# A change to a kernel

A Trainium2 kernel in raw Bass. Each change is traced through the code before it is run; then its result is given, and at the end why.

## The inputs

From the reference program:

~~~python
kernel_name = 'mk_macaron_d1_jaxref_r4_99d15d'
~~~

The reference program's inputs, by name, type and shape:

~~~text
L0_attn_x: float32 [8, 512, 256]
L0_attn_Wq: float32 [256, 256]
L0_attn_Wk: float32 [256, 256]
L0_attn_Wv: float32 [256, 512]
L0_attn_Wg: float32 [256, 512]
L0_attn_Wgk: float32 [256, 4]
L0_attn_bgk: float32 [4]
L0_attn_Wo: float32 [512, 256]
L0_attn_gnorm_w: float32 [128]
L0_ffn_router_w: float32 [256, 8]
L0_ffn_router_b: float32 [8]
L0_ffn_sw1: float32 [256, 512]
L0_ffn_sb1: float32 [512]
L0_ffn_sw2: float32 [512, 256]
L0_ffn_sb2: float32 [256]
L0_ffn_rw1: float32 [8, 256, 512]
L0_ffn_rb1: float32 [8, 512]
L0_ffn_rw2: float32 [8, 512, 256]
L0_ffn_rb2: float32 [8, 256]
~~~

## The kernel

This version passes the check below. Parts that the changes do not touch are left out, as marked.

~~~python
from contextlib import ExitStack
import numpy as np
import concourse.bass as bass
from concourse import mybir
# ... lines 5 to 10 stand in the diff
T = 4096
D = 256
TILES = T // P
GT = 4
G = TILES // GT
GN = GT * P
KD = D // P
H = 512
KH = H // P
E = 8
# ... lines 21 to 27 stand in the diff
JOBS = FULL + HALVES
# ... lines 29 to 35 stand in the diff
        self.cycle, self.at = cycle + at // CYCLE, at % CYCLE
        self.half = self.at == CYCLE - 1
        self.number = CYCLE * self.cycle + self.at
        self.tiles = GT // 2 if self.half else GT
# ... lines 40 to 45 stand in the diff
    for at in range(first, CYCLE):
        run(Job(0, at))
    with eng.Fori(1, HALVES - 1) as cycle:
        for at in range(CYCLE):
            run(Job(cycle, at))
    for at in range((HALVES - 1) * CYCLE, last):
        run(Job(0, at))
# ... lines 53 to 55 left out
NH, DK, DV = 4, 64, 128
WALL = 2 * NH * DK + 2 * NH * DV
GLN = 16.0
NEVER = -1e4
def wait_apart(eng, k, sem, value):
    eng.wait_ge(sem, value)
# ... lines 62 to 76 stand in the diff
        ps = ctx.enter_context(nc.psum_tensor("const_ps", [P, 512], F32))
        sb2 = ctx.enter_context(nc.sbuf_tensor("sb2_rows", [P, D], F32))
        all_ones = ctx.enter_context(nc.sbuf_tensor("all_ones", [P, E, E], F32))
        block = ctx.enter_context(nc.Block())
        x_rows = dram["x"].rearrange("b n d -> (b n) d").rearrange("(t p) d -> p t d", p=P)
        @block.sync
        def _(sp):
            for g in range(4):
# ... lines 85 to 91 stand in the diff
            act.dma_start(b1_rows[KH:NX * KH, :],
                          dram["rb1"].rearrange("e (c p) -> (e c) p", p=P)).then_inc(small_in, 16)
# ... lines 94 to 96 left out
            act.dma_start(sb2[:, :], dram["sb2"].rearrange("(o d) -> o d", o=1).to_broadcast([P, D])).then_inc(small_in, 16)
            act.wait_ge(small_in, 80)
        @block.gpsimd
# ... lines 100 to 109 stand in the diff
                      allow_small_or_imprecise_dtypes=True).then_inc(zeroed, 1)
            pool.iota(k.expert_numbers[:, :], pattern=[[1, E]], base=0, channel_multiplier=0,
                      allow_small_or_imprecise_dtypes=True).then_inc(zeroed, 1)
            pool.memset(k.pair_numbers[:, :], float(JOBS)).then_inc(zeroed, 1)
            pool.memset(k.is_full[:, :], 0.0).then_inc(zeroed, 1)
            cycles = HALVES * CYCLE
            def by_cycle(numbers):
                return numbers[:, 0:cycles].rearrange("p (c a) -> p c a", a=CYCLE)
            pool.wait_ge(zeroed, 9)
            for numbers, start in ((k.pair_numbers, 0), (k.single_numbers, HALVES)):
                pool.iota(by_cycle(numbers)[:, :, 0:CYCLE - 1], pattern=[[CYCLE - 1, HALVES], [1, CYCLE - 1]], base=start,
                          channel_multiplier=0, allow_small_or_imprecise_dtypes=True)
                pool.iota(numbers[:, cycles:JOBS], pattern=[[1, JOBS - cycles]], base=start + HALVES * (CYCLE - 1),
                          channel_multiplier=0, allow_small_or_imprecise_dtypes=True)
# ... lines 124 to 132 stand in the diff
            pool.affine_select(out=k.lower[:, :, :], in_=all_ones[:, :, :], compare_op=ALU.is_ge, fill=0.0, base=-1,
                               pattern=[[1, E], [-1, E]], channel_multiplier=0).then_inc(built, 1)
            pool.affine_select(out=k.ident[:, :], in_=k.ident[:, :], compare_op=ALU.not_equal, fill=1.0,
                               base=0, pattern=[[-1, P]], channel_multiplier=1).then_inc(built, 1)
        @block.tensor
        def _(pe):
            pe.wait_ge(built, 3)
            pe.wait_ge(small_in, 80)
            pe.transpose(ps[:, 0:NX * KH], b1_rows[:, :], k.ident[0:NX * KH, 0:NX * KH]).then_inc(turned, 1)
        @block.vector
        def _(dve):
            dve.wait_ge(turned, 1)
            dve.tensor_copy(k.b1[:, :, :], ps[:, 0:NX * KH].rearrange("p (x c) -> p x c", x=NX)).then_inc(built, 1)
            dve.tensor_scalar(k.half_sb2[:, :], sb2[:, :], 0.5, None, ALU.mult).then_inc(built, 1)
class Weights:
    def __init__(self, nc, ctx, name):
        def sb(n, shape, dt=F32):
            return ctx.enter_context(nc.sbuf_tensor(f"{name}_{n}", shape, dt))
        def sem(n):
            return nc.alloc_semaphore(f"{name}_{n}")
# ... lines 153 to 172 left out
def ffn(nc, k, dram, w, name):
    with ExitStack() as ctx:
        def sem(n):
            return nc.alloc_semaphore(f"{name}_{n}")
        def sb(n, shape, dt=F32):
            return ctx.enter_context(nc.sbuf_tensor(f"{name}_{n}", shape, dt))
        h32 = sb("h32", [P, KH, GN])
# ... lines 180 to 192 stand in the diff
        def area(buf, at, *shape):
            n = int(np.prod(shape))
            flat = buf[:, at:at + n]
            if len(shape) == 1:
                return flat
            names = ["a", "b", "c"][:len(shape)]
            return flat.rearrange(f"p ({' '.join(names)}) -> p {' '.join(names)}", **dict(zip(names, shape)))
        xn = [area(b, 0, GT, D) for b in early_bufs[0:2]]
        xT32 = [area(b, 0, KD, GN) for b in early_bufs[2:4]]
        TE = TILES * E
        logits, chosen, best, next_best = (area(early_bufs[0], n * TE, TILES, E) for n in range(4))
# ... lines 204 to 210 stand in the diff
        var_eps = sb("var_eps", [P, 2, GT])
        rstd = sb("rstd", [P, 2, GT])
# ... lines 213 to 224 left out
        passed_by = owned
        slot_f = sb("slot_f", [P, TOP, TILES])
# ... lines 227 to 254 stand in the diff
            def rsqrt(g, p):
                wait_apart(pool, k, agg_done, g + 1)
                pool.tensor_scalar(var_eps[:, p, :], mean_var[:, p, :, 1], EPS, None, ALU.add).then_inc(eps_done, 1)
                pool.wait_ge(eps_done, g + 1)
                pool.tensor_tensor(rstd[:, p, :], var_eps[:, p, :], k.neg_half[:, 0:GT], ALU.pow).then_inc(rstd_done, 1)
            with pool.Fori(0, G // 2) as j:
                rsqrt(2 * j, 0)
# ... lines 262 to 283 stand in the diff
                    pool.indirect_dma_start(dram["slot_y"], bass.IndirectOffsetOnAxis(ap=out_ids[:, t:t + 1], axis=0),
                                            rows_out[:, t, :], None).then_inc(rows_stored, 16)
# ... lines 286 to 307 stand in the diff
                sp.wait_ge(w.w1_split, j + 1)
                sp.dma_start(w.w1_in[:, :, :], one(w1_dram, e)).then_inc(w.w1_loaded, 16)
            def load_w2(j, e):
                sp.wait_ge(w.w2_split, j + 1)
                sp.dma_start(w.w2_in[:, :, :], one(w2_dram, e)).then_inc(w.w2_loaded, 16)
            def expert_of(j):
                return sp.value_load(k.job_expert[0:1, bass.ds(j, 1)], min_val=0, max_val=E - 1)
            sp.wait_ge(tables_ready, 1)
# ... lines 316 to 326 left out
        def _(act):
            def copy(g, p, reuse):
                act.wait_ge(x_turned, g + 1)
# ... lines 330 to 332 left out
                for kd in range(KD):
                    last = act.activation(xT32[p][:, kd, :], hid_ps[:, 2 * p + kd, :], ACT.Copy)
# ... lines 335 to 341 stand in the diff
            w.w2_high(act, 0)
            with act.Fori(1, G // 2 - 1) as j:
# ... lines 344 to 349 left out
            def w1_high(n, i):
                act.wait_ge(hid_done, KH * i)
# ... lines 352 to 361 left out
            def high(i, reuse, width=GN):
                for c in range(KH):
                    act.wait_ge(gelu_done, KH * i + c + 1)
                    if reuse and c < KH - 1:
                        act.wait_ge(chunk_used, (KH - 1) * (i - 1) + c + 1)
                    elif reuse:
                        act.wait_ge(out_done, GT * i)
                    act.activation(h_hi[:, c, 0:width], h32[:, c, 0:width], ACT.Copy).then_inc(h_hi_done, 1)
            def job_high(j, i):
                act.wait_ge(turned, j.number + 1)
                act.wait_ge(hid_done, KH * i)
                for kd in range(KD):
                    last = act.activation(jobT_hi[:, kd, 0:j.width], turn_ps[:, kd, 0:j.width], ACT.Copy)
# ... lines 375 to 395 stand in the diff
            high(0, False)
            with act.Fori(1, G - 1) as g:
                hidden(shared_bias, g, True)
                high(g, True)
            hidden(shared_bias, G - 1, True)
# ... lines 401 to 410 stand in the diff
                for t in range(GT):
                    last = dve.bn_stats(stats[:, p, t, :], k.x[:, GT * g + t, :])
                last.then_inc(stats_done, 1)
            def aggregate(g, p):
                wait_apart(dve, k, stats_done, g + 1)
# ... lines 416 to 425 stand in the diff
                                             rstd[:, p, t:t + 1], ALU.subtract, ALU.mult)
                last.then_inc(xn_done, 1)
            def x_low(g, p):
                dve.wait_ge(hi_done, g + 1)
# ... lines 430 to 437 stand in the diff
                for c in range(KH):
                    dve.wait_ge(h_hi_done, KH * i + c + 1)
                    dve.tensor_tensor(h_lo[:, c, 0:width], h32[:, c, 0:width], h_hi[:, c, 0:width].bitcast(F32),
                                      ALU.subtract).then_inc(h_split, 1)
            def job_low(j):
                dve.wait_ge(jobT_hi_done, j.number + 1)
                width = j.width
                dve.tensor_tensor(jobT_lo[:, :, 0:width], turn_ps[:, :, 0:width], jobT_hi[:, :, 0:width].bitcast(F32),
                                  ALU.subtract).then_inc(job_split, 1)
            def base(g):
                xg = k.x[:, bass.ds(GT * g, GT), :]
                dve.tensor_tensor(xg, xg, k.half_sb2[:, :].unsqueeze(1).to_broadcast([P, GT, D]), ALU.add).then_inc(based, 1)
            def add(g):
                dve.wait_ge(based, g + 1)
                for a in range(GT // 2):
                    dve.wait_ge(out_done, GT * g + 2 * a + 2)
                    xt = k.x[:, bass.ds(GT * g + 2 * a, 2), :]
                    dve.scalar_tensor_tensor(out=xt, in0=out_ps[:, a, :].rearrange("p (t d) -> p t d", t=2), scalar=0.5,
                                             in1=xt, op0=ALU.mult, op1=ALU.add).then_inc(out_taken, 2)
            def take(j, reuse):
                dve.wait_ge(b2_loaded, 16 * j.number + 16)
# ... lines 459 to 476 stand in the diff
            statistics(1, 1)
# ... lines 478 to 498 stand in the diff
            def link(ins):
                links[0] += 1
# ... lines 501 to 507 stand in the diff
            dve.tensor_tensor(probs[:, :, :], logits[:, :, :], top[:, :].unsqueeze(2).to_broadcast([P, TILES, E]),
                              ALU.subtract).then_inc(exp_in, 1)
# ... lines 510 to 526 left out
            a, step = 0, 1
            while step < TILES:
# ... lines 529 to 531 left out
                a, step = 1 - a, 2 * step
# ... lines 533 to 561 left out
            link(dve.tensor_tensor(picked[:, 0, :, :], picked[:, 0, :, :], by_tile(single_slot[:, :]), ALU.mult))
            link(dve.tensor_tensor(slot[:, :, :], slot[:, :, :], picked[:, 0, :, :], ALU.add))
# ... lines 564 to 573 stand in the diff
            link(dve.tensor_tensor(probs[:, :, :], probs[:, :, :], total[:, :].unsqueeze(2).to_broadcast([P, TILES, E]),
                                   ALU.mult))
            dve.wait_ge(chosen_done, 1)
# ... lines 577 to 596 left out
            link(dve.tensor_tensor(owned[:, :, :], owner[:, :].unsqueeze(2).to_broadcast([P, JOBS, E]),
                                   k.expert_numbers[:, :].unsqueeze(1).to_broadcast([P, JOBS, E]), ALU.is_equal))
            link(dve.tensor_tensor(owned_b1[:, :, :, :], owned[:, :, :].unsqueeze(2).to_broadcast([P, JOBS, KH, E]),
# ... lines 600 to 617 stand in the diff
            def job_and_take(j):
                job(j)
# ... lines 620 to 634 left out
        def _(pe):
# ... lines 636 to 660 left out
            def first(xs, i, start, width=GN):
                for c in range(KH):
                    if not start:
                        pe.wait_ge(gelu_done, KH * i + c + 1 - HB)
                    passes = [(w1, xs(n, kd), kd) for kd in range(KD) for w1, n in ((w.w1_hi, 0), (w.w1_hi, 1), (w.w1_lo, 0))]
                    for n, (w1, x, kd) in enumerate(passes):
                        last = pe.matmul(hid_ps[:, c % HB, 0:width], w1[:, kd, c * P:(c + 1) * P], x,
                                         start=(n == 0), stop=(n == len(passes) - 1))
                    last.then_inc(hid_done, 1)
            def second(i, reuse, tiles=GT):
                for c in range(KH):
                    pe.wait_ge(h_split, KH * i + c + 1)
                    for t in range(tiles):
                        if reuse and c == 0:
                            pe.wait_ge(out_taken, GT * (i - 1) + (t + 1 if tiles == GT else GT))
                        for n, (h, w2) in enumerate(((h_hi, w.w2_hi), (h_hi, w.w2_lo), (h_lo, w.w2_hi))):
                            last = pe.matmul(out_ps[:, t // 2, (t % 2) * D:(t % 2 + 1) * D], h[:, c, t * P:(t + 1) * P], w2[:, c, :],
                                             start=(c == 0 and n == 0 and t % 2 == 0), stop=(c == KH - 1 and n == 2), skip_group_check=True)
                        if c == KH - 1:
                            last.then_inc(out_done, GT // tiles)
                    if c < KH - 1:
                        last.then_inc(chunk_used, 1)
            def group(g):
                return lambda n, kd: (k.xT_hi, k.xT_lo)[n][:, kd, bass.ds(g * GN, GN)]
# ... lines 685 to 694 stand in the diff
                    for t in range(j.tiles):
                        last = pe.transpose(turn_ps[:, kd, t * P:(t + 1) * P], rows_in[:, t, kd * P:(kd + 1) * P], k.ident[:, :])
                last.then_inc(turned, 1)
            def job_first(j):
                pe.wait_ge(w.w1_split, j.number + 2)
                pe.wait_ge(job_split, j.number + 1)
                first(job_rows(j.width), G + j.number, False, j.width)
            def job_second(j):
                pe.wait_ge(w.w2_split, j.number + 2)
                second(G + j.number, True, j.tiles)
            def job(j):
                job_first(j)
                turn(j.ahead(1), True)
                job_second(j.ahead(-1))
            pe.wait_ge(w.w1_split, 1)
            pe.wait_ge(lo_done, G)
            first(group(0), 0, True)
            pe.wait_ge(chosen_done, 1)
            for n, tri in enumerate((k.earlier, k.ones)):
# ... lines 714 to 723 stand in the diff
            job_first(Job(0, 0))
            turn(Job(0, 1), True)
# ... lines 726 to 730 left out
def combine(nc, k, dram, name, stores):
    R = 4
    with ExitStack() as ctx:
# ... lines 734 to 740 left out
        out_rows = dram["out"].rearrange("b n d -> (b n) d").rearrange("(g t p) d -> g p t d", t=GT, p=P)
# ... lines 742 to 776 left out
def attention(nc, k, dram):
    with ExitStack() as ctx:
        def sem(n):
            return ctx.enter_context(nc.semaphore(f"attn_{n}"))
        def sb(n, shape, dt=F32):
            return ctx.enter_context(nc.sbuf_tensor(f"attn_{n}", shape, dt))
        def bank(n):
            return ctx.enter_context(nc.psum_tensor(f"attn_{n}_ps", [P, 512], F32))
# ... lines 785 to 798 left out
        xn = sb("xn", [P, GT, D])
# ... lines 800 to 843 left out
        xn_done, turned, copied, hi_done, split_done = (sem("xn_done"), sem("turned"), sem("copied"), sem("hi_done"),
# ... lines 845 to 880 left out
        def _(sp):
            y_rows = dram["slot_y"][0:TOP * T].rearrange("(g t p a) d -> g p t a d", t=GT, p=P, a=TOP)
            def load_outputs(b, reuse):
                if reuse:
                    sp.wait_ge(both_added, b)
# ... lines 886 to 888 left out
            for n, (name, width) in enumerate((("Wq", 256), ("Wk", 256), ("Wv", 512), ("Wg", 512))):
                at = (0, 256, 512, 1024)[n]
                sp.dma_start(w_in[:, :, at:at + width], dram[name].rearrange("(k p) n -> p k n", p=P)).then_inc(w_in_in[n // 2], 16)
            sp.dma_start(wo_in[:, :, :], dram["Wo"].rearrange("(h p) d -> p h d", p=P)).then_inc(loaded, 16)
            sp.dma_start(gnorm[:, :], dram["gnorm_w"].rearrange("(p o) -> p o", o=1)).then_inc(loaded, 16)
            sp.dma_start(wgk[:, :, :], dram["Wgk"].rearrange("(k p) h -> p k h", p=P)).then_inc(loaded, 16)
# ... lines 895 to 901 stand in the diff
            pool.memset(causal[:, :], 0.0).then_inc(const_made, 1)
            pool.memset(q_pad[:, :, :, :], 0.0).then_inc(const_made, 1)
            pool.memset(state[:, :, :, :], 0.0).then_inc(const_made, 1)
            pool.wait_ge(const_made, 3)
            pool.affine_select(out=upto[:, :], in_=k.ones[:, :], compare_op=ALU.is_ge, fill=0.0, base=0,
                               pattern=[[1, P]], channel_multiplier=-1).then_inc(const_ready, 1)
            pool.affine_select(out=causal[:, :], in_=causal[:, :], compare_op=ALU.is_ge, fill=NEVER, base=0,
                               pattern=[[1, P]], channel_multiplier=-1).then_inc(const_ready, 1)
            pool.wait_ge(const_ready, 2)
            def norm_rsqrt(b):
                wait_apart(pool, k, agg_done, b + 1)
                pool.tensor_scalar(var_eps[:, :], mean_var[:, :, 1], EPS, None, ALU.add).then_inc(eps_done, 1)
# ... lines 914 to 954 left out
        def _(dve):
# ... lines 956 to 976 left out
            def scale(b, reuse):
                if reuse:
                    dve.wait_ge(turned, b)
                dve.wait_ge(rstd_done, b + 1)
                for t in range(GT):
                    last = dve.tensor_scalar(xn[:, t, :], k.x[:, GT * b + t, :], mean_var[:, t, 0:1], rstd[:, t:t + 1],
                                             ALU.subtract, ALU.mult)
                last.then_inc(xn_done, 1)
# ... lines 985 to 1077 left out
            def gate_out(b, c):
# ... lines 1079 to 1082 left out
                for h in range(NH):
                    cols = slice(h * DV, (h + 1) * DV)
# ... lines 1085 to 1245 left out
        def _(pe):
# ... lines 1247 to 1310 left out
            def mid(b, c):
# ... lines 1312 to 1324 left out
                for a in range(2):
# ... lines 1326 to 1329 left out
                    for h in (2 * a, 2 * a + 1):
                        cols = slice(h * DV, (h + 1) * DV)
# ... lines 1332 to 1380 left out
def store(nc, k, dram):
    with ExitStack() as ctx:
        stored = ctx.enter_context(nc.semaphore("stored"))
        block = ctx.enter_context(nc.Block())
        rows = dram["out"].rearrange("b n d -> (b n) d").rearrange("(t p) d -> p t d", p=P)
        @block.sync
        def _(sp):
            for g in range(4):
                sp.dma_start(rows[:, 8 * g:8 * g + 8, :], k.x[:, 8 * g:8 * g + 8, :]).then_inc(stored, 16)
            sp.wait_ge(stored, 64)
def macaron(nc, dram, parts=("ffn1", "attn", "ffn2")):
    k = Core()
    with ExitStack() as ctx:
        def sb(n, shape, dt=F32):
            return ctx.enter_context(nc.sbuf_tensor(n, shape, dt))
# ... lines 1396 to 1398 left out
        k.router_w = sb("router_w", [P, KD, E])
        k.router_b = sb("router_b", [P, E])
# ... lines 1401 to 1410 stand in the diff
        k.expert_numbers = sb("expert_numbers", [P, E])
# ... lines 1412 to 1422 stand in the diff
        k.ffns = 0
        constants(nc, k, dram)
        for part in parts:
            if part == "attn":
                attention(nc, k, dram)
# ... lines 1428 to 1434 stand in the diff
                    k.ffns += 1
                    ffn(nc, k, dram, w, part)
                if part == parts[-1]:
# ... lines 1438 to 1445 left out
def kernel(**inputs):
# ... lines 1447 to 1451 left out
    arrays, dram = {}, {}
    for name, short in _INS.items():
        a = _np.ascontiguousarray(inputs[name])
        arrays[f"in_{short}"] = a
        dram[short] = nc.dram_tensor(f"in_{short}", a.shape, _mybir.dt.from_np(a.dtype), kind="ExternalInput").ap()
    shape = inputs["L0_attn_x"].shape
    dram["out"] = nc.dram_tensor("out_x", shape, _mybir.dt.float32, kind="ExternalOutput").ap()
# ... lines 1459 to 1461 left out
~~~

## The check

Each version is built for the chip and then run in the instruction-level simulator with its race detector on. The run must end, and the outputs must be finite and agree with the reference within bounds. A version can fail by a data race, a semaphore race, a deadlock, NaN or inf, wrong values, a read of memory that it has not written, or a refusal by the build. The simulator fills memory that was never written with NaN and refuses most reads of bytes that still belong to an earlier tile. The race detector takes semaphore waits and drains, with what follows from them, as order. Queue order serves between TensorE's matmuls and transposes, except in the row-tile case below; on another engine it does not order a compute instruction's write after an earlier compute instruction's read, whatever the distance. It also counts as data races, when nothing orders them, two engines on one PSUM bank and 32-partition quadrant, reads included; two matmuls from different row tiles of one tiling mode into one bank and quadrant; and two Pool instructions in which different Q7 cores both read or both write the same 16 partitions, the cores being counted from each operand's start partition. A wait on an engine's compute instruction covers its earlier compute instructions. Most reads of SBUF or PSUM bytes last written under another tensor's name are refused, padding included.

## Change 1, to the kernel above

~~~diff
--- before.py
+++ after.py
@@ -5,6 +5,8 @@
 P = 128
 F32 = mybir.dt.float32
 F32R = mybir.dt.float32r
+BF16 = mybir.dt.bfloat16
+U32 = mybir.dt.uint32
 ALU = mybir.AluOpType
 ACT = mybir.ActivationFunctionType
 AX_X = mybir.AxisListType.X
@@ -21,7 +23,6 @@
 NX = E + 1
 TOP = 2
 SLOTS = GN
-ROW = D + 1
 UNITS = 2 * TOP * T // SLOTS + E - 1
 FULL = UNITS // 2
 HALVES = E // 2
@@ -29,7 +30,10 @@
 def enough():
     return all((UNITS - o) // 2 + max(o - HALVES, 0) <= FULL for o in range(E + 1))
 assert enough()
-SLOT_ROWS = FULL * SLOTS + HALVES * SLOTS // 2
+COLS = (FULL * SLOTS + HALVES * SLOTS // 2) // P
+PAIRS = TOP * TILES
+CHUNKS = 4
+CP = PAIRS // CHUNKS
 CYCLE = FULL // HALVES + 1
 class Job:
     def __init__(self, cycle, at):
@@ -40,6 +44,7 @@
         self.width = self.tiles * P
         self.of_its_kind = self.cycle if self.half else (CYCLE - 1) * self.cycle + self.at
         self.tiles_before = (GT * (CYCLE - 1) + GT // 2) * self.cycle + GT * self.at
+        self.cols = GT * FULL + GT // 2 * self.of_its_kind if self.half else GT * self.of_its_kind
     def ahead(self, n):
         return Job(self.cycle, self.at + n)
 def all_jobs(eng, run, first=0, last=JOBS):
@@ -62,15 +67,10 @@
     eng.sem_inc(k.passed, 1)
 class Core:
     pass
-def zero_slots(eng, k, dram):
-    with eng.Fori(0, SLOT_ROWS // SLOTS) as j:
-        eng.dma_start(dram["slot_x"].rearrange("(j p r) d -> j p r d", p=P, r=SLOTS // P)[bass.ds(j, 1)]
-                      .rearrange("o p r d -> p (o r) d"), k.zero_rows[:, :, :]).then_inc(k.slots_zeroed, 16)
 def constants(nc, k, dram):
     with ExitStack() as ctx:
         small_in = ctx.enter_context(nc.semaphore("small_in"))
         zeroed = ctx.enter_context(nc.semaphore("zeroed"))
-        slots_named = ctx.enter_context(nc.semaphore("slots_named"))
         built = ctx.enter_context(nc.semaphore("built"))
         turned = ctx.enter_context(nc.semaphore("turned"))
         b1_rows = ctx.enter_context(nc.sbuf_tensor("b1_rows", [NX * KH, P], F32))
@@ -85,7 +85,6 @@
                 if g == 1:
                     sp.wait_ge(small_in, 80)
                 sp.dma_start(k.x[:, 8 * g:8 * g + 8, :], x_rows[:, 8 * g:8 * g + 8, :]).then_inc(k.x_in[g], 16)
-            sp.wait_ge(slots_named, 1)
         @block.scalar
         def _(act):
             act.dma_start(b1_rows[0:KH, :], dram["sb1"].rearrange("(c p) -> c p", p=P)).then_inc(small_in, 16)
@@ -100,10 +99,16 @@
         def _(pool):
             pool.memset(k.ident[:, :], 0.0).then_inc(zeroed, 1)
             pool.memset(k.neg_half[:, :], -0.5).then_inc(zeroed, 1)
-            pool.memset(k.zero_rows[:, :, :], 0.0).then_inc(zeroed, 1)
-            pool.wait_ge(zeroed, 3)
-            pool.iota(k.zero_rows[:, :, D], pattern=[[1, SLOTS // P]], base=TOP * T, channel_multiplier=SLOTS // P,
-                      allow_small_or_imprecise_dtypes=True).then_inc(slots_named, 1)
+            pool.iota(k.spare_rows[:, :], pattern=[[0, COLS // GT], [P, GT]], base=TOP * T + 1, channel_multiplier=1,
+                      allow_small_or_imprecise_dtypes=True).then_inc(zeroed, 1)
+            pool.iota(k.lane_numbers[:, :], pattern=[[1, P]], base=0, channel_multiplier=0,
+                      allow_small_or_imprecise_dtypes=True)
+            pool.iota(k.col_numbers[:, :], pattern=[[1, COLS]], base=0, channel_multiplier=0,
+                      allow_small_or_imprecise_dtypes=True)
+            pool.iota(k.tile_numbers[:, :], pattern=[[1, TILES]], base=0, channel_multiplier=0,
+                      allow_small_or_imprecise_dtypes=True)
+            pool.iota(k.in_tile[:, :], pattern=[[1, TOP]], base=1, channel_multiplier=TOP,
+                      allow_small_or_imprecise_dtypes=True)
             pool.memset(all_ones[:, :, :], 1.0).then_inc(zeroed, 1)
             pool.memset(k.ones[:, :], 1.0).then_inc(zeroed, 1)
             pool.iota(k.job_starts[:, :, :], pattern=[[SLOTS // 2, 2], [SLOTS, T // SLOTS]], base=0, channel_multiplier=0,
@@ -124,9 +129,7 @@
             pool.iota(by_cycle(k.single_numbers)[:, :, CYCLE - 1], pattern=[[1, HALVES]], base=0, channel_multiplier=0,
                       allow_small_or_imprecise_dtypes=True)
             pool.memset(by_cycle(k.is_full)[:, :, 0:CYCLE - 1], 1.0)
-            pool.memset(k.is_full[:, cycles:JOBS], 1.0)
-            pool.iota(k.pair_rows[:, :, :], pattern=[[1, TOP], [TOP * P, TILES]], base=0, channel_multiplier=TOP,
-                      allow_small_or_imprecise_dtypes=True).then_inc(zeroed, 1)
+            pool.memset(k.is_full[:, cycles:JOBS], 1.0).then_inc(zeroed, 1)
             pool.wait_ge(zeroed, 10)
             pool.affine_select(out=k.earlier[:, :], in_=k.ones[:, :], compare_op=ALU.is_ge, fill=0.0, base=-1,
                                pattern=[[1, P]], channel_multiplier=-1).then_inc(built, 1)
@@ -180,13 +183,18 @@
         h_hi = sb("h_hi", [P, KH, GN], F32R)
         with ExitStack() as early:
             early_bufs = [early.enter_context(nc.sbuf_tensor(f"{name}_early{n}", [P, width], F32))
-                          for n, width in enumerate((GT * D, GT * D, GT * ROW, GT * D, E * TILES * E))]
+                          for n, width in enumerate((GT * D, GT * D, GT * D, GT * D, E * TILES * E))]
         jobT_hi, jobT_lo = sb("jobT_hi", [P, KD, SLOTS], F32R), sb("jobT_lo", [P, KD, SLOTS], F32R)
-        rows_in, rows_out = sb("rows_in", [P, GT, ROW]), sb("rows_out", [P, GT, D])
+        rows_in, rows_out = sb("rows_in", [P, GT, D]), sb("rows_out", [P, GT, D])
         h_lo = sb("h_lo", [P, KH, GN], F32R)
         b2_in = sb("b2_in", [P, D])
-        out_rows = sb("out_rows", [P, JOBS, GT])
-        out_ids = sb("out_ids", [P, GT], mybir.dt.uint32)
+        in_ids, out_ids = sb("in_ids", [P, GT], U32), sb("out_ids", [P, GT], U32)
+        lane_is, col_is = sb("lane_is", [P, 2, CP, P], BF16), sb("col_is", [P, 2, CP, 2, COLS], BF16)
+        slot_int = sb("slot_int", [P, 3, TOP, TILES], U32)
+        slot_part = sb("slot_part", [P, 2, TOP, TILES])
+        found = sb("found", [P, 2, COLS])
+        pair_row, spare = sb("pair_row", [P, COLS]), sb("spare", [P, COLS])
+        pair_int = sb("pair_int", [P, COLS], U32)
         HB = 4
         hid_ps = ctx.enter_context(nc.psum_tensor(f"{name}_hid_ps", [P, HB, GN], F32))
         turn_ps = ctx.enter_context(nc.psum_tensor(f"{name}_turn_ps", [P, KD, SLOTS], F32))
@@ -204,7 +212,7 @@
         probs, rank, slot = (area(early_bufs[1], n * TE, TILES, E) for n in range(3))
         tiles_sum, picked = area(early_bufs[3], 0, 2, TE), area(early_bufs[3], 2 * TE, 2, TE)
         tiles_sum, picked = (b.rearrange("p a (t e) -> p a t e", e=E) for b in (tiles_sum, picked))
-        owned_b1 = area(early_bufs[2], 0, JOBS, KH * E).rearrange("p j (c e) -> p j c e", e=E)
+        owned_b1 = sb("owned_b1", [P, JOBS, KH, E])
         beats = early_bufs[4][:, :].rearrange("p (j t e) -> p j t e", j=E, e=E)
         stats = sb("stats", [P, 2, GT, 6])
         mean_var = sb("mean_var", [P, 2, GT, 2])
@@ -227,28 +235,26 @@
         top = sb("top", [P, TILES])
         total = sb("total", [P, TILES])
         out_ps = ctx.enter_context(nc.psum_tensor(f"{name}_out_ps", [P, GT // 2, 512], F32))
-        scattered, rows_loaded, turned = sem("scattered"), sem("rows_loaded"), sem("turned")
+        rows_loaded, turned = sem("rows_loaded"), sem("turned")
         jobT_hi_done, job_split = sem("jobT_hi_done"), sem("job_split")
         hid_done, gelu_done, h_hi_done, h_split = sem("hid_done"), sem("gelu_done"), sem("h_hi_done"), sem("h_split")
         chunk_used, out_done, out_taken = sem("chunk_used"), sem("out_done"), sem("out_taken")
-        rows_stored, b2_loaded, ids_done, rows_noted, based = (sem("rows_stored"), sem("b2_loaded"), sem("ids_done"),
-                                                               sem("rows_noted"), sem("based"))
-        first_rows_loaded = sem("first_rows_loaded")
-        first_half_in, first_rest_in, renamed = sem("first_half_in"), sem("first_rest_in"), sem("renamed")
+        rows_stored, b2_loaded, ids_done, based = sem("rows_stored"), sem("b2_loaded"), sem("ids_done"), sem("based")
         logit_ps = turn_ps[:, 0, 0:TE]
+        found_ps = turn_ps[:, 0, 0:2 * COLS]
         count_ps = turn_ps[:, 1, 0:2 * TE].rearrange("p (n t e) -> p n t e", n=2, e=E)
         stats_done, agg_done, rstd_done, eps_done = sem("stats_done"), sem("agg_done"), sem("rstd_done"), sem("eps_done")
-        xn_done, x_turned, copied, kept = sem("xn_done"), sem("x_turned"), sem("copied"), sem("kept")
+        xn_done, x_turned, copied = sem("xn_done"), sem("x_turned"), sem("copied")
+        kept = [sem("kept0"), sem("kept1")]
+        chunk_named, chunk_found, tokens_ready = sem("chunk_named"), sem("chunk_found"), sem("tokens_ready")
+        in_ids_done = sem("in_ids_done")
         hi_done, lo_done, logits_done = sem("hi_done"), sem("lo_done"), sem("logits_done")
         chain, exp_in, exp_out, diag_zero = sem("chain"), sem("exp_in"), sem("exp_out"), sem("diag_zero")
-        chosen_done, counted, slots_ready, tables_ready = (sem("chosen_done"), sem("counted"), sem("slots_ready"),
-                                                           sem("tables_ready"))
+        chosen_done, counted, tables_ready = sem("chosen_done"), sem("counted"), sem("tables_ready")
         block = ctx.enter_context(nc.Block())
         w1_dram = dram["rw1"].rearrange("e (k p) h -> e p k h", p=P)
         w2_dram = dram["rw2"].rearrange("e (k p) d -> e p k d", p=P)
-        slots = dram["slot_x"]
-        x_full = slots[0:FULL * SLOTS].rearrange("(j p t) d -> j p t d", t=GT, p=P)
-        x_half = slots[FULL * SLOTS:SLOT_ROWS].rearrange("(j p t) d -> j p t d", t=GT // 2, p=P)
+        xn_groups = dram["xn_rows"].rearrange("(g t p) d -> g p t d", t=GT, p=P)
         @block.gpsimd
         def _(pool):
             pool.memset(beats[:, :, :, :], 0.0).then_inc(diag_zero, 1)
@@ -262,22 +268,19 @@
                 rsqrt(2 * j + 1, 1)
             w.w1_low(pool, 0)
             w.w2_low(pool, 0)
-            pool.wait_ge(slots_ready, 1)
-            pool.wait_ge(k.slots_zeroed, 16 * (SLOT_ROWS // SLOTS) * k.ffns)
-            def scatter(a, tiles, sem):
-                for t in tiles:
-                    pool.indirect_dma_start(dram["slot_x"], bass.IndirectOffsetOnAxis(ap=k.slot_ids[:, a, t:t + 1], axis=0),
-                                            k.xn[:, t, :], None).then_inc(sem, 16)
-            halves = (range(TILES // 2), range(TILES // 2, TILES))
-            sems = (first_half_in, first_rest_in)
-            for tiles, sem in zip(halves, sems):
-                scatter(0, tiles, sem)
-            for n, (tiles, sem) in enumerate(zip(halves, sems)):
-                pool.wait_ge(sem, 16 * len(tiles))
-                pool.tensor_copy(k.xn[:, tiles[0]:tiles[-1] + 1, D], k.pair_rows[:, 1, tiles[0]:tiles[-1] + 1]).then_inc(renamed, 1)
-                pool.wait_ge(renamed, n + 1)
-                scatter(1, tiles, scattered)
-            def store(j):
+            def gather(j, first=False):
+                if not first:
+                    pool.wait_ge(turned, j.number)
+                    wait_apart(pool, k, rows_loaded, 16 * j.tiles_before)
+                pool.tensor_copy(in_ids[:, 0:j.tiles], k.slot_tokens[:, bass.ds(j.cols, j.tiles)]).then_inc(in_ids_done, 1)
+                wait_apart(pool, k, in_ids_done, j.number + 1)
+                for t in range(j.tiles):
+                    pool.indirect_dma_start(rows_in[:, t, :], None, dram["xn_rows"],
+                                            bass.IndirectOffsetOnAxis(ap=in_ids[:, t:t + 1], axis=0)).then_inc(rows_loaded, 16)
+            def store(j, first=False):
+                if not first:
+                    pool.wait_ge(rows_stored, 16 * j.tiles_before)
+                pool.tensor_copy(out_ids[:, 0:j.tiles], k.slot_outs[:, bass.ds(j.cols, j.tiles)]).then_inc(ids_done, 1)
                 pool.wait_ge(ids_done, j.number + 1)
                 for t in range(j.tiles):
                     wait_apart(pool, k, out_taken, GT * (G + j.number) + GT // j.tiles * (2 * (t // 2) + 2))
@@ -286,22 +289,35 @@
             def load_b2(number):
                 e = pool.value_load(k.job_expert[0:1, bass.ds(number, 1)], min_val=0, max_val=E - 1)
                 pool.dma_start(b2_in[:, :], dram["rb2"][bass.ds(e, 1)].to_broadcast([P, D])).then_inc(b2_loaded, 16)
-            def store_and_load(j):
-                store(j)
+            def store_and_gather(j, first=False):
+                store(j, first)
                 load_b2(j.number + 1)
+                gather(j.ahead(4))
+            pool.wait_ge(tokens_ready, 1)
+            for p in range(2):
+                pool.wait_ge(kept[p], 16 * (G // 2))
+            gather(Job(0, 0), True)
             pool.wait_ge(tables_ready, 1)
-            pool.wait_ge(scattered, 16 * TILES)
-            pool.dma_start(rows_in[:, :, :], x_full[0:1].rearrange("o p t d -> p (o t) d")).then_inc(first_rows_loaded, 16)
             load_b2(0)
-            all_jobs(pool, store_and_load, last=JOBS - 1)
-            store(Job(0, JOBS - 1))
+            for n in range(1, 4):
+                gather(Job(0, n))
+            store_and_gather(Job(0, 0), True)
+            all_jobs(pool, store_and_gather, first=1, last=JOBS - 4)
+            for n in range(JOBS - 4, JOBS):
+                store(Job(0, n))
+                if n < JOBS - 1:
+                    load_b2(n + 1)
             pool.wait_ge(rows_stored, 16 * Job(0, JOBS).tiles_before)
         @block.sync
         def _(sp):
             sp.dma_start(w.w1_in[:, :, :], dram["sw1"].rearrange("(k p) h -> p k h", p=P)).then_inc(w.w1_loaded, 16)
             sp.dma_start(w.w2_in[:, :, :], dram["sw2"].rearrange("(k p) d -> p k d", p=P)).then_inc(w.w2_loaded, 16)
-            if k.ffns == 1:
-                zero_slots(sp, k, dram)
+            def keep(g, p):
+                sp.wait_ge(xn_done, g + 1)
+                sp.dma_start(xn_groups[bass.ds(g, 1)].rearrange("o p t d -> p (o t) d"), xn[p][:, :, :]).then_inc(kept[p], 16)
+            with sp.Fori(0, G // 2) as j:
+                keep(2 * j, 0)
+                keep(2 * j + 1, 1)
             def one(ap, i):
                 return ap[bass.ds(i, 1)].rearrange("o p a b -> p (o a) b")
             def load_w1(j, e):
@@ -335,7 +351,6 @@
                 last.then_inc(copied, 1)
                 act.wait_ge(copied, g + 1)
                 act.activation(k.xT_hi[:, :, bass.ds(g * GN, GN)], xT32[p][:, :, :], ACT.Copy).then_inc(hi_done, 1)
-                act.activation(k.xn[:, bass.ds(GT * g, GT), 0:D], xn[p][:, :, :], ACT.Copy).then_inc(kept, 1)
             copy(0, 0, False)
             copy(1, 1, False)
             w.w1_high(act, 0)
@@ -375,21 +390,14 @@
                 last.then_inc(jobT_hi_done, 1)
             def bias_of(j):
                 return lambda c: k.job_b1[:, bass.ds(j.number, 1), c]
-            def load_rows(j):
-                act.wait_ge(turned, j.number)
-                act.wait_ge(rows_noted, j.number)
-                src = (x_half if j.half else x_full)[bass.ds(j.of_its_kind, 1)]
-                act.dma_start(rows_in[:, 0:j.tiles, :], src.rearrange("o p t d -> p (o t) d")).then_inc(rows_loaded, 16)
             def shared_bias(c):
                 return k.b1[:, 0, c:c + 1]
-            def job(j, prefetch=2):
+            def job(j, ahead=True):
                 i = G + j.number
                 hidden(bias_of(j), i, True, j.width)
-                if prefetch:
+                if ahead:
                     w1_high(j.number + 2, i + 1)
                     job_high(j.ahead(1), i + 1)
-                    if prefetch > 1:
-                        load_rows(j.ahead(2))
                 high(i, True, j.width)
                 w2_high(j.number + 1, i)
             hidden(shared_bias, 0, False)
@@ -401,10 +409,8 @@
             w1_high(1, G)
             high(G - 1, True)
             job_high(Job(0, 0), G)
-            load_rows(Job(0, 1))
-            all_jobs(act, job, last=JOBS - 2)
-            job(Job(0, JOBS - 2), 1)
-            job(Job(0, JOBS - 1), 0)
+            all_jobs(act, job, last=JOBS - 1)
+            job(Job(0, JOBS - 1), False)
         @block.vector
         def _(dve):
             def statistics(g, p):
@@ -416,10 +422,10 @@
                 for t in range(GT):
                     last = dve.bn_aggr(mean_var[:, p, t, :], stats[:, p, t, :])
                 last.then_inc(agg_done, 1)
-            def scale(g, p, reuse):
-                if reuse:
+            def scale(g, p, times):
+                if times is not None:
                     dve.wait_ge(x_turned, g - 1)
-                    dve.wait_ge(kept, g - 1)
+                    wait_apart(dve, k, kept[p], times)
                 dve.wait_ge(rstd_done, g + 1)
                 for t in range(GT):
                     last = dve.tensor_scalar(xn[p][:, t, :], k.x[:, GT * g + t, :], mean_var[:, p, t, 0:1],
@@ -430,8 +436,8 @@
                 at = bass.ds(g * GN, GN)
                 dve.tensor_tensor(k.xT_lo[:, :, at], xT32[p][:, :, :], k.xT_hi[:, :, at].bitcast(F32),
                                   ALU.subtract).then_inc(lo_done, 1)
-            def step(g, p, reuse):
-                scale(g, p, reuse)
+            def step(g, p, times):
+                scale(g, p, times)
                 aggregate(g + 1, 1 - p)
                 statistics(g + 2, p)
             def low(i, width=GN):
@@ -459,18 +465,10 @@
                 if reuse:
                     wait_apart(dve, k, rows_stored, 16 * j.tiles_before)
                 n, share = j.tiles, GT // j.tiles
-                dve.tensor_copy(out_ids[:, 0:n], out_rows[:, bass.ds(j.number, 1), 0:n].rearrange("p o t -> p (o t)")).then_inc(ids_done, 1)
                 for a in range(n // 2):
                     dve.wait_ge(out_done, GT * (G + j.number) + share * (2 * a + 2))
                     dve.tensor_tensor(rows_out[:, 2 * a:2 * a + 2, :], out_ps[:, a, :].rearrange("p (t d) -> p t d", t=2),
                                       b2_in[:, :].unsqueeze(1).to_broadcast([P, 2, D]), ALU.add).then_inc(out_taken, 2 * share)
-            def note(j, reuse=True):
-                if reuse:
-                    wait_apart(dve, k, rows_loaded, 16 * j.number)
-                else:
-                    dve.wait_ge(first_rows_loaded, 16)
-                n = j.tiles
-                dve.tensor_copy(out_rows[:, bass.ds(j.number, 1), 0:n].rearrange("p o t -> p (o t)"), rows_in[:, 0:n, D]).then_inc(rows_noted, 1)
             if k.ffns == 1:
                 dve.wait_ge(k.x_in[0], 16)
             statistics(0, 0)
@@ -478,21 +476,21 @@
             aggregate(0, 0)
             if k.ffns == 1:
                 dve.wait_ge(k.x_in[1], 16)
-            step(0, 0, False)
-            step(1, 1, False)
+            step(0, 0, None)
+            step(1, 1, None)
             x_low(0, 0)
             if k.ffns == 1:
                 dve.wait_ge(k.x_in[2], 16)
                 dve.wait_ge(k.x_in[3], 16)
             with dve.Fori(1, G // 2 - 1) as j:
-                step(2 * j, 0, True)
+                step(2 * j, 0, 16 * j)
                 x_low(2 * j - 1, 1)
-                step(2 * j + 1, 1, True)
+                step(2 * j + 1, 1, 16 * j)
                 x_low(2 * j, 0)
-            scale(G - 2, 0, True)
+            scale(G - 2, 0, 16 * (G // 2 - 1))
             aggregate(G - 1, 1)
             x_low(G - 3, 1)
-            scale(G - 1, 1, True)
+            scale(G - 1, 1, 16 * (G // 2 - 1))
             x_low(G - 2, 0)
             x_low(G - 1, 1)
             links = [0]
@@ -501,7 +499,8 @@
                 ins.then_inc(chain, 1)
                 dve.wait_ge(chain, links[0])
             dve.wait_ge(logits_done, G)
-            dve.wait_ge(kept, G)
+            for p in range(2):
+                dve.wait_ge(kept[p], 16 * (G // 2))
             link(dve.tensor_tensor(logits[:, :, :], logit_ps.rearrange("p (t e) -> p t e", e=E),
                                    k.router_b[:, :].unsqueeze(1).to_broadcast([P, TILES, E]), ALU.add))
             link(dve.tensor_reduce(top[:, :], logits[:, :, :], AX_X, ALU.max))
@@ -564,10 +563,43 @@
             dve.tensor_tensor(picked[:, 0, :, :], slot[:, :, :], best[:, :, :], ALU.mult)
             link(dve.tensor_tensor(picked[:, 1, :, :], slot[:, :, :], next_best[:, :, :], ALU.mult))
             link(dve.tensor_reduce(slot_f[:, :, :], picked[:, :, :, :], AX_X, ALU.add))
-            dve.tensor_copy(k.xn[:, :, D], k.pair_rows[:, 0, :])
-            dve.tensor_copy(k.slot_ids[:, :, :], slot_f[:, :, :]).then_inc(slots_ready, 1)
+            link(dve.tensor_copy(slot_int[:, 0, :, :], slot_f[:, :, :]))
+            dve.tensor_scalar(slot_int[:, 1, :, :], slot_int[:, 0, :, :], P - 1, None, ALU.bitwise_and)
+            link(dve.tensor_scalar(slot_int[:, 2, :, :], slot_int[:, 0, :, :], 7, None, ALU.logical_shift_right))
+            link(dve.tensor_copy(slot_part[:, :, :, :], slot_int[:, 1:3, :, :]))
+            low(0)
+            def name_slots(n):
+                a, at, b = n // (CHUNKS // TOP), n % (CHUNKS // TOP) * CP, n % 2
+                if n > 1:
+                    dve.wait_ge(chunk_found, n - 1)
+                lane, col = slot_part[:, 0, a, at:at + CP], slot_part[:, 1, a, at:at + CP]
+                dve.tensor_tensor(lane_is[:, b, :, :], k.lane_numbers[:, :].unsqueeze(1).to_broadcast([P, CP, P]),
+                                  lane.unsqueeze(2).to_broadcast([P, CP, P]), ALU.is_equal)
+                link(dve.tensor_tensor(col_is[:, b, :, 1, :], k.col_numbers[:, :].unsqueeze(1).to_broadcast([P, CP, COLS]),
+                                       col.unsqueeze(2).to_broadcast([P, CP, COLS]), ALU.is_equal))
+                link(dve.tensor_scalar(col_is[:, b, :, 0, :], col_is[:, b, :, 1, :], k.in_tile[:, a:a + 1], None, ALU.mult))
+                dve.tensor_tensor(col_is[:, b, :, 1, :], col_is[:, b, :, 1, :],
+                                  k.tile_numbers[:, at:at + CP].unsqueeze(2).to_broadcast([P, CP, COLS]), ALU.mult
+                                  ).then_inc(chunk_named, 1)
+            name_slots(0)
+            name_slots(1)
             base(0)
-            low(0)
+            base(1)
+            low(1)
+            add(0)
+            name_slots(2)
+            name_slots(3)
+            dve.wait_ge(chunk_found, CHUNKS)
+            link(dve.tensor_copy(found[:, :, :], found_ps.rearrange("p (v c) -> p v c", v=2)))
+            dve.scalar_tensor_tensor(out=spare[:, :], in0=found[:, 0, :], scalar=0.0, in1=k.spare_rows[:, :],
+                                     op0=ALU.is_equal, op1=ALU.mult)
+            link(dve.scalar_tensor_tensor(out=pair_row[:, :], in0=found[:, 1, :], scalar=float(TOP * P), in1=found[:, 0, :],
+                                          op0=ALU.mult, op1=ALU.add))
+            dve.scalar_tensor_tensor(out=spare[:, :], in0=pair_row[:, :], scalar=-1.0, in1=spare[:, :], op0=ALU.add, op1=ALU.add)
+            link(dve.tensor_scalar(pair_row[:, :], pair_row[:, :], -1.0, 0.0, ALU.add, ALU.max))
+            dve.tensor_copy(k.slot_outs[:, :], spare[:, :])
+            link(dve.tensor_copy(pair_int[:, :], pair_row[:, :]))
+            dve.tensor_scalar(k.slot_tokens[:, :], pair_int[:, :], 1, None, ALU.logical_shift_right).then_inc(tokens_ready, 1)
             dve.wait_ge(exp_out, 1)
             link(dve.tensor_reduce(total[:, :], probs[:, :, :], AX_X, ALU.add))
             link(dve.reciprocal(total[:, :], total[:, :]))
@@ -600,18 +632,16 @@
                                    k.b1[:, 1:NX, :].rearrange("p e c -> p c e").unsqueeze(1).to_broadcast([P, JOBS, KH, E]),
                                    ALU.mult))
             dve.tensor_reduce(k.job_b1[:, :, :], owned_b1[:, :, :, :], AX_X, ALU.add).then_inc(tables_ready, 1)
-            with dve.Fori(1, G - 1) as g:
+            with dve.Fori(2, G - 1) as g:
                 base(g)
                 low(g)
                 add(g - 1)
             base(G - 1)
             w.w1_low(dve, 1)
             low(G - 1)
-            note(Job(0, 0), False)
             job_low(Job(0, 0))
             add(G - 2)
             def job(j):
-                note(j.ahead(1))
                 w.w1_low(dve, j.number + 2)
                 job_low(j.ahead(1))
                 low(G + j.number, j.width)
@@ -685,10 +715,7 @@
             def job_rows(width):
                 return lambda n, kd: (jobT_hi, jobT_lo)[n][:, kd, 0:width]
             def turn(j, reuse):
-                if reuse:
-                    pe.wait_ge(rows_loaded, 16 * j.number)
-                else:
-                    pe.wait_ge(first_rows_loaded, 16)
+                pe.wait_ge(rows_loaded, 16 * j.tiles_before + 16 * j.tiles)
                 if reuse:
                     pe.wait_ge(job_split, j.number)
                 for kd in range(KD):
@@ -714,10 +741,22 @@
                 last = pe.matmul(turn_ps[:, 1, n * TILES * E:(n + 1) * TILES * E], tri[:, :],
                                  chosen[:, :, :].rearrange("p t e -> p (t e)"), start=True, stop=True)
             last.then_inc(counted, 1)
+            def find_slots(n):
+                pe.wait_ge(chunk_named, n + 1)
+                for i in range(CP):
+                    last = pe.matmul(found_ps, lane_is[:, n % 2, i, :], col_is[:, n % 2, i, :, :].rearrange("p v c -> p (v c)"),
+                                     start=(n == 0 and i == 0), stop=(n == CHUNKS - 1 and i == CP - 1))
+                last.then_inc(chunk_found, 1)
             pe.wait_ge(w.w2_split, 1)
             first(group(1), 1, False)
             second(0, False)
-            with pe.Fori(2, G) as g:
+            find_slots(0)
+            find_slots(1)
+            first(group(2), 2, False)
+            second(1, True)
+            find_slots(2)
+            find_slots(3)
+            with pe.Fori(3, G) as g:
                 first(group(g), g, False)
                 second(g - 1, True)
             turn(Job(0, 0), False)
@@ -895,7 +934,6 @@
             sp.dma_start(bgk[:, :], dram["bgk"].rearrange("(o h) -> o h", o=1).to_broadcast([P, NH])).then_inc(loaded, 16)
             with sp.Fori(1, B) as b:
                 load_outputs(b, True)
-            zero_slots(sp, k, dram)
             sp.wait_ge(loaded, 64)
         @block.gpsimd
         def _(pool):
@@ -1401,10 +1439,13 @@
         k.b1 = sb("b1", [P, NX, KH])
         k.half_sb2 = sb("half_sb2", [P, D])
         k.job_b1 = sb("job_b1", [P, JOBS, KH])
-        k.pair_rows = sb("pair_rows", [P, TOP, TILES])
+        k.spare_rows = sb("spare_rows", [P, COLS])
+        k.lane_numbers = sb("lane_numbers", [P, P])
+        k.col_numbers = sb("col_numbers", [P, COLS])
+        k.tile_numbers = sb("tile_numbers", [P, TILES])
+        k.in_tile = sb("in_tile", [P, TOP])
         k.gate = sb("gate", [P, TILES, E])
         k.ones = sb("ones", [P, P])
-        k.zero_rows = sb("zero_rows", [P, SLOTS // P, ROW])
         k.earlier = sb("earlier", [P, P])
         k.lower = sb("lower", [P, E, E])
         k.job_starts = sb("job_starts", [P, 2, T // SLOTS])
@@ -1412,11 +1453,11 @@
         k.pair_numbers = sb("pair_numbers", [P, JOBS])
         k.single_numbers = sb("single_numbers", [P, JOBS])
         k.is_full = sb("is_full", [P, JOBS])
-        k.slot_ids = sb("slot_ids", [P, TOP, TILES], mybir.dt.uint32)
+        k.slot_tokens = sb("slot_tokens", [P, COLS], U32)
+        k.slot_outs = sb("slot_outs", [P, COLS], U32)
         k.pair_gate = sb("pair_gate", [P, TOP, TILES])
         k.job_expert = sb("job_expert", [P, JOBS], mybir.dt.int32)
-        k.slots_zeroed = ctx.enter_context(nc.semaphore("slots_zeroed"))
-        dram["slot_x"] = nc.dram_tensor("slot_x", (SLOT_ROWS, ROW), F32, kind="Internal").ap()
+        dram["xn_rows"] = nc.dram_tensor("xn_rows", (T, D), F32, kind="Internal").ap()
         dram["slot_y"] = nc.dram_tensor("slot_y", (TOP * T + SLOTS, D), F32, kind="Internal").ap()
         k.passed = ctx.enter_context(nc.semaphore("passed"))
         k.x_in = [ctx.enter_context(nc.semaphore(f"x_in{g}")) for g in range(4)]
@@ -1428,7 +1469,6 @@
                 continue
             with nc.cleanup_on_exit():
                 with ExitStack() as phase:
-                    k.xn = phase.enter_context(nc.sbuf_tensor(f"{part}_xn", [P, TILES, ROW], F32))
                     k.xT_hi = phase.enter_context(nc.sbuf_tensor(f"{part}_xT_hi", [P, KD, T], F32R))
                     k.xT_lo = phase.enter_context(nc.sbuf_tensor(f"{part}_xT_lo", [P, KD, T], F32R))
                     w = Weights(nc, phase, part)
~~~

### Trace

1. The diff, hunk by hunk.
- Constants: BF16 and U32 added, ROW dropped. COLS = (19*512 + 4*256)/128 = 84, PAIRS = 64, CHUNKS = 4, CP = 16. `Job.cols` added.
- Slot zeroing: `zero_slots`, `slots_named`, `zero_rows` and `slots_zeroed` removed.
- Pool constants: new iotas `spare_rows`, `lane_numbers`, `col_numbers`, `tile_numbers`, `in_tile`.
- ffn buffers: `early2` and `rows_in` shrink to GT*D. New: `in_ids`, `lane_is`, `col_is`, `slot_int`, `slot_part`, `found`, `pair_row`, `spare`, `pair_int`. `owned_b1` gets its own tensor.
- PSUM: `found_ps` is columns 0:168 of the first bank of `turn_ps`.
- Semaphores: `kept` becomes a pair; `chunk_named`, `chunk_found`, `tokens_ready`, `in_ids_done` are new.
- Pool: the scatter becomes `gather`; `store` now makes `out_ids`.
- SP: `keep` writes `xn_rows`. ACT: `load_rows` and the k.xn copy leave.
- DVE: `scale` waits on `kept[p]`; `note` leaves; `name_slots` and the pair decoding enter. base(1), low(1) and add(0) move forward.
- PE: `turn` waits on tile totals; `find_slots` enters; the loop starts at 3.
- Core: `slot_tokens`, `slot_outs` and `xn_rows` replace `slot_ids`, `slot_x` and `k.xn`.

2. Do the column numbers tile the slots? A full job has cols 4*of_its_kind, from 0 to 72, and a half job 76 + 2*cycle, from 76 to 82 with two columns. The end is 84. Slot s goes to lane s & 127 and column s >> 7; the first half slot, 9728, gives 76. They tile exactly.

3. Are the decoded values right? `in_tile` is 1 + a + 2p, at most 256, exact in bf16. The tile number is at most 31. The matmul sums lane one-hots against (in_tile, tile) columns, so an occupied slot yields 256*tile + 2p + a + 1. After -1 it is the `slot_y` row, and >>1 gives tile*128 + p, the `xn_rows` row. An empty slot gives spare = -1 + 8193 + p + 128*(c%4), at most 8703, inside 8704 rows; its token is max(-1, 0) = 0. Values and bounds hold.

4. Pool constants. `zeroed` increments before the first wait: ident, neg_half, spare_rows, all_ones, ones, job_starts, expert_numbers, pair_numbers, is_full. That is 9, matching `wait_ge(zeroed, 9)`; the last memset brings 10.

5. Do tensors at reused addresses clash? After `early` closes, jobT_hi, jobT_lo, rows_in and rows_out are 1024 floats each and h_lo is 2048, over early0 to early4. `rows_in` lies over xT32[0]. Gather starts after `tokens_ready`, which sits on DVE behind x_low, `logits_done` and `kept`. `owned_b1` no longer lies there. `h_lo` lies over beats and is first written by low(0), after the slots exist. ACT's jobT_hi over early0 needs `turned`, hence the PE loop's end and low(6), behind the tables on DVE. Lines 577 to 596 are left out, so their own early accesses cannot be seen.

6. `kept`: scale(2j, 0, 16*j) needs j finished stores of parity 0. At j = 1 that is 16, and at the last, scale(6), 48. keep(g+2) needs xn_done g+3, so only one DMA per semaphore is in flight. Closed.

7. Can PE and DVE lock around the new chunks? DVE: low(0), names 0 and 1, base(0), base(1), low(1), add(0), names 2 and 3. PE: first(1), second(0), find 0 and 1, first(2), second(1), find 2 and 3. second(1) needs out_taken from add(0), which needs from PE only out_done of second(0). name_slots(2) needs chunk_found 1, from find 0, which comes before second(1) on PE. The loop at g = 2 does low(2), then add(1), and second(2) needs both. There is no cycle.

8. Can the gathers lock? gather(j+4) waits for turned j+4, the count after turn(j+3), in PE job(j+2). That needs job_low(j+2) and job_low(j+1), both ahead of take(j) on DVE, and store(j) has already seen take(j). Nothing there needs store(j+1). gather(3) needs turn(2), which does not need store(0). take(j+1) needs store(j), issued earlier. At the tail, gather(22) comes in store_and_gather(18), and stores 19 to 22 follow. Closed.

9. `in_ids` is rewritten after rows_loaded reaches 16*tiles_before, and `out_ids` after rows_stored does. PE's `rows_loaded` total can be met only by all tiles, since the next gather waits for `turned`. The Trainium skill's DMA page says only the full count shows that the data landed; these waits use full counts.

10. PSUM: DVE reads `found_ps` after chunk_found 4. turn(Job(0, 0)) writes that bank only after rows_loaded, hence after tokens_ready. No unordered pair there.

11. DVE hazards among the added instructions. In `name_slots`, `col_is[..., 0, :]` is computed from `col_is[..., 1, :]` under `link`, so the in-place rewrite of the second half comes after a wait. Is the decoding guarded alike? `link(... out=pair_row ...)` orders pair_row's creation. Then comes, without link, `dve.scalar_tensor_tensor(out=spare[:, :], in0=pair_row[:, :], scalar=-1.0, in1=spare[:, :], ...)`, which reads all 84 columns. The next instruction is `link(dve.tensor_scalar(pair_row[:, :], pair_row[:, :], -1.0, 0.0, ALU.add, ALU.max))`, which writes the same 84 columns. Its link waits only after it has been issued. Between read and write stands no wait or drain. The check says that queue order on an engine other than TensorE does not order a write after an earlier read. The two accesses are unordered on every schedule, in both ffns.

12. Remaining places. `slot_outs` and `pair_int` read after a link covering both writes, and `tokens_ready` covers the copy of `slot_outs`. bf16 operands in SBUF are legal for the matmul, and 168 fp32 columns fit a bank. The masks and shifts run on uint32 in raw-bit mode. The new buffers take less SBUF than `k.xn` and `zero_rows` gave up.

13. Weighing. Values, counts, space and progress hold. The one fault found is the write of `pair_row` after the unlinked read that makes `spare`, certain to be unordered by the stated rule. The remaining doubt is whether the detector really flags two neighbouring vector instructions. The forecast is a data race.

Verdict before the run: it fails with a data race (chance of passing: 21 in 100).

### Result

The version passed the check. It also gave the right result on a Trainium2 chip.

## Why change 1 passed

A near version failed with a data race:

~~~text
RaceCondition: Single-core race (core 0)
WRITE(ffn1_early2) without proper synchronization with prior op WRITE(ffn1_rows_in) that updates ffn1_rows_loaded to 16, but this WRITE only waited on ffn1_rows_loaded >= 0. The prior op is SDMA packets on SWDGE queue 0 (qPoolDynamic) engines 0,1,2,3,4,5,6,7,8,9,10,11,12,13,14,15 (#0 on engine 0).
[cut]
~~~

From that version to this one:

~~~diff
--- before.py
+++ after.py
@@ -213,5 +213,5 @@
         tiles_sum, picked = area(early_bufs[3], 0, 2, TE), area(early_bufs[3], 2 * TE, 2, TE)
         tiles_sum, picked = (b.rearrange("p a (t e) -> p a t e", e=E) for b in (tiles_sum, picked))
-        owned_b1 = area(early_bufs[2], 0, JOBS, KH * E).rearrange("p j (c e) -> p j c e", e=E)
+        owned_b1 = sb("owned_b1", [P, JOBS, KH, E])
         beats = early_bufs[4][:, :].rearrange("p (j t e) -> p j t e", j=E, e=E)
         stats = sb("stats", [P, 2, GT, 6])
@@ -274,5 +274,5 @@
                     wait_apart(pool, k, rows_loaded, 16 * j.tiles_before)
                 pool.tensor_copy(in_ids[:, 0:j.tiles], k.slot_tokens[:, bass.ds(j.cols, j.tiles)]).then_inc(in_ids_done, 1)
-                pool.wait_ge(in_ids_done, j.number + 1)
+                wait_apart(pool, k, in_ids_done, j.number + 1)
                 for t in range(j.tiles):
                     pool.indirect_dma_start(rows_in[:, t, :], None, dram["xn_rows"],
~~~

The most fragile place is the first gather. `gather(Job(0, 0), True)` is issued after `pool.wait_ge(tokens_ready, 1)` and the `kept` waits, but before `pool.wait_ge(tables_ready, 1)`. Its DMAs write `rows_in`, which takes the released bytes of `early_bufs[2]`. DVE forms `owned_b1` only after it has signalled `tokens_ready`.

In the near version `owned_b1` was `area(early_bufs[2], 0, JOBS, KH * E)`: 23 * 32 = 736 of the 1024 floats that `rows_in` reuses. Nothing made DVE wait for the gather's DMAs. The message names this pair of tensors: `WRITE(ffn1_early2)` against `WRITE(ffn1_rows_in)`, with a wait on `ffn1_rows_loaded` only `>= 0`. Here `owned_b1 = sb("owned_b1", [P, JOBS, KH, E])` has its own bytes.

The kernel before the change also kept `owned_b1` in that buffer. It was protected because its `rows_in` load came after `pool.wait_ge(tables_ready, 1)`, which the reduction reading `owned_b1` signals.

The deciding rule, from the check, is that only waits, drains and what follows from them count as order here. The Trainium skill's DMA page agrees that the full semaphore count is what shows a DMA's data has landed. The message says nothing of the other differing line, `wait_apart(pool, k, in_ids_done, j.number + 1)`. Its need alone is not run.

The trace in hindsight. Step 11 went wrong. It called `out=spare[:, :], in0=pair_row[:, :]` followed by the in-place `tensor_scalar` on `pair_row` a certain race on every schedule. The pair is printed and has no wait between its two instructions, so the reading of the code was right. The wording of the check supports the suspicion, yet the run reported nothing, so rule and result disagree here. No printed line or message tells why, and the certainty rested on the rule's wording alone.

Step 13 made that one pair decisive, although it recorded doubt about the detector.

Step 5 reached the real hazard. It put `rows_in` over `xT32[0]`, which is `early_bufs[2]`, and noted that `owned_b1` had left. It did not connect this with the gather that now precedes `pool.wait_ge(tables_ready, 1)`. The new order of those Pool lines and the line `owned_b1 = sb(...)` would have shown why the move was made. The counts in steps 2, 3, 4 and 6 hold on recount.

To carry over. When a DMA into a buffer that reuses released bytes is moved to an earlier signal, list every later use of the old tensor and check that each is finished at the new signal or has moved to other bytes.
